# A change to a kernel

A Trainium2 kernel in raw Bass. Each change is traced through the code before it is run; then its result is given, and at the end why.

## The inputs

From the reference program:

~~~python
kernel_name = 'mk_xattn_ffn_d1_seqx_r4_6728f7'
~~~

The reference program's inputs, by name, type and shape:

~~~text
x: float32 [4, 1024, 256]
ctx_1024: float32 [4, 64, 256]
L0_xattn_Wq: float32 [256, 256]
L0_xattn_bq: float32 [256]
L0_xattn_Wk: float32 [256, 256]
L0_xattn_bk: float32 [256]
L0_xattn_Wv: float32 [256, 256]
L0_xattn_bv: float32 [256]
L0_ffn_gate_w: float32 [256, 8]
L0_ffn_w1: float32 [8, 256, 1024]
L0_ffn_w2: float32 [8, 1024, 256]
~~~

## The kernel

This version passes the check below. Parts that the changes do not touch are left out, as marked.

~~~python
from contextlib import ExitStack
import concourse.bass as bass
from concourse import mybir
F32 = mybir.dt.float32
F32R = mybir.dt.float32r
F16 = mybir.dt.float16
I32 = mybir.dt.int32
I16 = mybir.dt.int16
ALU = mybir.AluOpType
ACT = mybir.ActivationFunctionType
AX = mybir.AxisListType
P = 128
# ... lines 13 to 17 left out
def build(nc, x, xT, ctxT_in, Wq, WkT, Wv, WvT, bv, small, w1, w2, out):
    B, T, C = x.shape
# ... lines 20 to 22 left out
    TC = T // P
    NC = B * TC
    KC = C // P
    HC = H // P
    GT = 4
    NG = NC // GT
    GB = TC // GT
    LB = CAP // P
    UB = 2
    NU = B // UB
    NL = UB * LB
# ... lines 34 to 38 left out
    BITS, RB = 15, 3
    KT = 2 ** RB - 1
    ROUNDS = BITS // RB
    HB = B // 2
    EX = E + 1
    SX = S + EX
    CX = C + EX
    VX = CX + 1
# ... lines 47 to 58 left out
    with ExitStack() as stack:
        def sb(name, shape, dt):
            return stack.enter_context(nc.sbuf_tensor(name, shape, dt))
        def sem(name):
            return stack.enter_context(nc.semaphore(name))
        bank = [stack.enter_context(nc.psum_tensor(f"bank{i}", [P, 512], F32)) for i in range(4)]
        wide = stack.enter_context(nc.psum_tensor("wide", [P, 4, 512], F32))
# ... lines 66 to 68 left out
        before = sb("before", [P, P], F16)
# ... lines 70 to 113 left out
        rinv = sb("rinv", [P, GT], F32)
# ... lines 115 to 159 left out
        xg = [sb(f"xg{g}", [P, NL, CX], F32) for g in range(NU)]
# ... lines 161 to 170 left out
        x_loaded = [sem(f"x_loaded{g}") for g in range(NG)]
        xT_loaded = [sem(f"xT_loaded{g}") for g in range(NG)]
# ... lines 173 to 195 left out
        attended = sem("attended")
        rinv_ready = sem("rinv_ready")
        extra_ready = sem("extra_ready")
# ... lines 199 to 209 left out
        normed = sem("normed")
        gexp = sem("gexp")
        steps_set = sem("steps_set")
# ... lines 213 to 216 left out
        key_ready = [sem(f"key_ready{h}") for h in range(2)]
# ... lines 218 to 240 left out
        block_ready = sem("block_ready")
# ... lines 242 to 245 left out
        own_set = sem("own_set")
# ... lines 247 to 253 left out
        w2_split = sem("w2_split")
        gathered = [sem(f"gathered{g}") for g in range(NU)]
# ... lines 256 to 261 left out
        x_split = sem("x_split")
# ... lines 263 to 266 left out
        h_split = sem("h_split")
        ff2_done = sem("ff2_done")
# ... lines 269 to 279 left out
        HALF = NC // 2
# ... lines 281 to 286 left out
        def attended_bank(g, i):
            if g == NG - 2:
                return bank[i] if i < 3 else wide[:, 0]
            if g == NG - 1:
                return wide[:, i + 1] if i < 3 else bank[3]
            return wide[:, i]
# ... lines 293 to 302 left out
        def first_list(h):
            return bank[5 - 2 * h][:, 0:HB * NL]
# ... lines 305 to 318 left out
        def y_tile(i):
            return bank[4 + i]
        def rows_done(g, e, i):
            return NL * (NU * e + g) + i + 1
        FIRST = NL // 2
        UF = FIRST * P
        def first_bank(k, rest):
            return bank[(4 if rest else 6) + k][:, 0:UF]
        def gathered_rows(g, e):
            return 16 * NL * (e + 1) - (16 * FIRST if g == 0 else 0)
# ... lines 329 to 341 stand in the diff
            return x_all[:].rearrange("p b c d -> p (b c) d")[:, bass.ts(g, GT), 0:C]
        def extra_cols(g):
            return x_all[:].rearrange("p b c d -> p (b c) d")[:, bass.ts(g, GT), C:CX]
# ... lines 345 to 351 left out
        def _(sp):
# ... lines 353 to 358 left out
            for g in range(NG):
# ... lines 360 to 370 left out
            def store_rows(g):
                sp.wait_ge(x1_ready, GT * (g + 1))
                sp.dma_start(out_g[:, g // GB, g % GB], xcols(g)).then_inc(rows_stored[g // (NG // 2)], 16)
# ... lines 374 to 379 left out
            for g in range(NG):
                if g == NG - 3:
                    sp.wait_ge(scored, NG)
# ... lines 383 to 388 left out
            def load_next(e, last):
                if not last:
                    sp.wait_ge(w2_split, HC * (e + 1))
                    if is_first(e):
                        sp.wait_ge(gathered[1], gathered_rows(1, e))
# ... lines 394 to 398 left out
            sp.wait_ge(rows_added, 16 * NU * NL * E)
        @block.gpsimd
        def _(pool):
# ... lines 402 to 408 left out
            pool.memset(wvT[:, :, CX:VX], 0.0).then_inc(consts, 1)
            pool.memset(bv_ext[:, CX:VX], 1.0).then_inc(consts, 1)
# ... lines 411 to 422 left out
            pool.memset(over[:, :, :, KT:], 0.0).then_inc(steps_set, 1)
            for r in range(ROUNDS):
                step = 2 ** (BITS - RB * (r + 1))
                pool.iota(step_bits[:, r], [[step, KT], [0, E]], base=step, channel_multiplier=0).then_inc(steps_set, 1)
            pool.iota(first_cand[:], [[2 ** (BITS - RB), KT], [0, HB * E]], base=2 ** (BITS - RB),
                      channel_multiplier=0).then_inc(steps_set, 1)
# ... lines 429 to 451 left out
            def gather(g, first=0):
                keep_wait(pool, pool_passed)
                for i in range(NL):
                    at = bass.IndirectOffsetOnAxis(ap=gidx[:, g * NL + i:g * NL + i + 1], axis=0)
                    pool.indirect_dma_start(out=xg[g][:, i, :], out_offset=None, in_=xn_dram,
                                            in_offset=at).then_inc(first_gathered if i < first else gathered[g], 16)
            def scatter(g, e):
                for i in range(NL):
                    pool.wait_ge(y_ready, NL + rows_done(g, e, i))
# ... lines 461 to 464 left out
            pool.memset(own[:], 0.0).then_inc(own_set, 1)
            pool.memset(own_first[:], 0.0).then_inc(own_set, 1)
            pool.wait_ge(own_set, 2)
            for b in range(B):
                at = slice(b * SL, (b + 1) * SL)
                pool.memset(own[at, b], 1.0).then_inc(own_set, 1)
                pool.memset(own_base[at, :], float(b * T)).then_inc(own_set, 1)
            pool.wait_ge(own_set, 2 + 2 * B)
            for b in range(HB):
                at = slice(b * SF, (b + 1) * SF)
                pool.memset(own_first[at, b], 1.0).then_inc(own_set, 1)
                for h in range(2):
                    pool.memset(base_first[at, h:h + 1], float((h * HB + b) * T)).then_inc(own_set, 1)
            for h in range(2):
                pool.wait_ge(rows_stored[h], 16 * (NG // 2))
            pool.sem_inc(settled, 1)
            pool.wait_ge(own_set, 2 + 2 * B + 3 * HB)
# ... lines 482 to 488 left out
            for j in range(HC):
                pool.wait_ge(w2_hi, j + 1)
                pool.tensor_tensor(w2lo[:, j], w2raw[:, j], w2hi[:, j].bitcast(F32), ALU.subtract).then_inc(w2_split, 1)
# ... lines 492 to 494 left out
            def expert(e, last):
# ... lines 496 to 505 left out
                if not last:
                    pool.wait_ge(rows_added, 16 * NU * NL * (e + 1))
# ... lines 508 to 510 left out
        def _(act):
# ... lines 512 to 515 left out
            def keys():
                act.wait_ge(small_loaded, 16)
                act.wait_ge(folded, 1)
                act.activation(kT[:, 0], bank[3][:, 0:256], ACT.Identity, bias=bk_sb[:, 0:1]).then_inc(kT0_ready, 1)
# ... lines 520 to 526 left out
            def folded_values():
# ... lines 528 to 530 left out
                act.activation(bv_ext[:, C:CX], wide[0:1, 2, 64:64 + EX], ACT.Copy).then_inc(wvT_ready, 1)
            def values(q):
                src = (wide[:, 0], bank[2])[q]
                act.wait_ge(folded, 8 + q)
                act.activation(v_sb[:, 2 * q], src[0:S, 0:VX], ACT.Copy).then_inc(v_ready, 1)
                act.activation(v_odd[S:P, q], src[S:P, 0:VX], ACT.Copy).then_inc(v_ready, 1)
            def copy_turned(g):
                act.wait_ge(prb_turned, g + 1)
                wait_count(act, attended, g - 1)
                act.activation(prbT[g % 2][:], bank[3][0:S, :], ACT.Copy).then_inc(prbT_ready, 1)
            def exponentials(g):
                act.wait_ge(score_ready, g + 1)
                act.activation(extra_cols(g), score_bank(g)[:, :, S:SX], ACT.Copy).then_inc(extra_ready, 1)
# ... lines 544 to 548 left out
            def squares(g):
                wait_count(act, squared, GT * g)
                for i in range(GT):
                    act.wait_ge(x1_ready, GT * g + i + 1)
                    act.activation(sq[:, i, :], xcols(g)[:, i, :], ACT.Square, bias=extra_cols(g)[:, i, E:EX],
                                   scale=-1.0 / CS, accum_out=columns_of(ss2, g)[:, i:i + 1]).then_inc(squared, 1)
# ... lines 555 to 558 left out
            copy_turned(0)
            values(0)
            exponentials(1)
            for g in range(NG - 2):
                if g > 0:
                    squares(g - 1)
                copy_turned(g + 1)
                exponentials(g + 2)
                if g == 1:
                    values(1)
            def gate_exp(lo, hi, n):
# ... lines 570 to 579 stand in the diff
                    a = act.activation(xcols(g)[:, i, :], xcols(g)[:, i, :], ACT.Identity, bias=m[:, i:i + 1],
                                       scale=rs[:, i:i + 1])
                a.then_inc(xn2_ready, 1)
            def keep_probabilities(h):
# ... lines 584 to 592 stand in the diff
            normalise(2)
            normalise(3)
            act.wait_ge(rows_stored[1], 16 * (NG // 2))
            act.wait_ge(nb2_ready, 2)
            keep_probabilities(1)
            with act.Fori(NG // 2, NG) as g:
# ... lines 599 to 609 left out
            def x_part(g, k, n, src=2):
                act.wait_ge(xg_turned, n)
                act.activation(xhi[g][:, k], bank[src][:], ACT.Copy).then_inc(x_hi, 1)
            def gelu(s, n, last):
                width = part(s, last)[3]
                act.wait_ge(ff1_done, n + 1)
                if not (isinstance(n, int) and n < 2):
                    act.wait_ge(h_split, n - 1)
                act.activation(hraw[s % 2][:, 0:width], bank[s % 2][:, 0:width], ACT.Gelu).then_inc(gelu_done, 1)
# ... lines 619 to 635 left out
                act.wait_ge(xg_turned, k + 1)
                act.activation(xhi[0][:, k, UF:UT], first_bank(k, True), ACT.Copy).then_inc(x_hi, 1)
            gelu(0, 0, False)
# ... lines 639 to 645 stand in the diff
                        x_part(0, s - next_step(e), 2 * NU * (e + 1) + s - next_step(e) + 1)
                    if s == 0:
                        act.wait_ge(ff1_done, ST * e + 2)
# ... lines 649 to 655 left out
                    if s > HC and not last:
                        j = s - HC - 1
                        act.wait_ge(ff2_done, (HC - 1) * (NU * e + 1) + j + 1)
# ... lines 659 to 661 left out
                    if s % HC == HC - 1:
                        if last and s >= HC:
                            half_of = (s - HC) // HC
                            y_rows(1, e, last, half_of * NL // 2, (half_of + 1) * NL // 2)
                        else:
                            y_rows(s // HC, e, last, 0, NL)
            run_experts(act, expert)
        @block.tensor
        def _(pe):
            def turn(dst, src, ident=identf):
                return pe.transpose(dst, src, ident[:])
# ... lines 673 to 709 left out
            def values(q):
# ... lines 711 to 713 left out
                pe.matmul(dst[:, 0:VX], ones_row[:], bv_ext[:], start=False, stop=True).then_inc(folded, 1)
            def keep_warm(dst, n):
                for _ in range(n):
                    turn(dst[:, 0:P], identf[:])
            def scores(g):
                pe.wait_ge(xT_loaded[g], 16)
                wait_count(pe, score_ready, g - 1)
                wait_count(pe, extra_ready, g - 1)
# ... lines 722 to 733 left out
            def attend(g):
                pe.wait_ge(prbT_ready, g + 1)
                if g == NG - 2:
                    pe.wait_ge(score_ready, NG)
                    pe.wait_ge(extra_ready, NG)
                elif g == NG - 1:
                    pe.wait_ge(x1_ready, GT * (NG - 2))
                    pe.wait_ge(prbT_ready, NG)
                else:
                    wait_count(pe, x1_ready, GT * g)
                for i in range(GT):
# ... lines 745 to 748 left out
                    if g >= NG - 2 and i == GT // 2 - 1:
                        t.then_inc(attended, 1)
                t.then_inc(attended, 1)
# ... lines 752 to 775 left out
            def count(h, q, n):
                pe.wait_ge(over_ready[h][q], n + 1)
                for c in range(q * HT, (q + 1) * HT):
                    t = pe.matmul(counts(h), over[:, h, c].rearrange("p k n -> p (k n)"), onesb[:, 0:1],
                                  start=(c == 0), stop=(c == TC - 1), skip_group_check=True)
                if q == 1:
                    t.then_inc(counted[h], 1)
            def raise_floor(h, n):
                r = n % ROUNDS
                pe.wait_ge(reached_ready[h], n + 1)
                pe.matmul(floors(h), reached[0:NQ, h:h + 1].to_broadcast([NQ, P]), raise_by[0:NQ, r],
                          start=(r == 0), stop=True, skip_group_check=True).then_inc(raised[h], 1)
            pe.wait_ge(raise_ready, ROUNDS)
            pe.wait_ge(steps_set, ROUNDS + 2)
            def first_half(n):
                count(0, 0, n)
                count(0, 1, n)
                raise_floor(0, n)
            def second_half(n):
                count(1, 0, n)
                count(1, 1, n)
                raise_floor(1, n)
            def both_counted(n, m):
                count(0, 0, n)
                count(0, 1, n)
                count(1, 0, m)
                raise_floor(0, n)
                count(1, 1, m)
            def both_raised(n, m):
                count(0, 0, n)
                count(0, 1, n)
                raise_floor(1, m)
                raise_floor(0, n)
# ... lines 809 to 815 left out
            def list_first(h):
                pe.wait_ge(first_tok_ready, h + 1)
                for c in range(TC):
                    if c % HT == 0:
                        pe.wait_ge(first_onehot, 2 * h + 1 + c // HT)
# ... lines 821 to 846 stand in the diff
                o = bases(E - 1)
                pe.matmul(o, before[:], sums, start=True, stop=False, skip_group_check=True)
                pe.matmul(o[:, :, 1], onesb[:], sums[:, :, 0], start=False, stop=True,
                          skip_group_check=True).then_inc(ranked, 1)
            def list_expert(e):
                pe.wait_ge(tok_ready, e)
                pe.wait_ge(onehot_ready, e)
                for c in range(TC):
                    t = pe.matmul(bank[3][:, 0:B * NB], onehot[:, :, :, c].rearrange("p b s -> p (b s)"),
# ... lines 856 to 866 stand in the diff
                if j == 0:
                    pe.wait_ge(x_hi, 2 * NU * e + 2 * (g + 1))
# ... lines 869 to 873 left out
                for w, xx in ((w1hi, xhi), (w1lo, xhi), (w1hi, xlo)):
                    if j == 0 and xx is xlo:
                        pe.wait_ge(x_split, 2 * NU * e + 2 * (g + 1))
                    for k in range(KC):
                        t = pe.matmul(bank[s % 2][:, 0:width], w[:, j, k, :], xx[g][:, k, cols], start=(m == 0), stop=(m == 5))
                        m += 1
                t.then_inc(ff1_done, 1)
            def ff2_tile(s, i, e, last):
# ... lines 882 to 902 left out
            def ff2(s, n, e, last):
                g, j, cols, width = part(s, last)
                if g == 0:
                    pe.wait_ge(w2_split, HC * e + j + 1)
                pe.wait_ge(h_split, n + 1)
# ... lines 908 to 911 left out
                if j < HC - 1:
                    t.then_inc(ff2_done, 1)
            def first_turn(k, rest):
                for i in range(FIRST):
                    t = turn(first_bank(k, rest)[:, i * P:(i + 1) * P],
                             xg[0][:, i + (FIRST if rest else 0), k * P:(k + 1) * P])
# ... lines 918 to 920 left out
            def first_high(s, rest):
                cols = first_cols(rest)
                pe.wait_ge(w1_split, s + 1)
                for w in (w1hi, w1lo):
                    for k in range(KC):
                        pe.matmul(bank[s][:, cols], w[:, s, k, :], xhi[0][:, k, cols], start=(w is w1hi and k == 0), stop=False)
            def first_low(s, rest):
                cols = first_cols(rest)
                for k in range(KC):
                    pe.wait_ge(x_split if rest else first_split, k + 1)
                    t = pe.matmul(bank[s][:, cols], w1hi[:, s, k, :], xlo[0][:, k, cols], start=False, stop=(k == KC - 1))
# ... lines 932 to 934 left out
                first_turn(k, False)
            keep_warm(bank[4], 4)
# ... lines 937 to 956 stand in the diff
                for s in (b, c, z):
                    ff1(s, ST * e + s, e, True)
                for s in (o, a, b, c):
                    pe.wait_ge(h_split, ST * e + s + 1)
                    ff2_tile(s, NL - 2, e, True)
                ff2_tile(o, NL - 1, e, True)
                pe.wait_ge(h_split, ST * e + z + 1)
                ff2_tile(z, NL - 2, e, True).then_inc(tile_done, 1)
                for s in (a, b, c, z):
                    t = ff2_tile(s, NL - 1, e, True)
                t.then_inc(tile_done, 1)
            def expert(e, last):
                steps = steps_of(last)
                for s in range(steps):
# ... lines 971 to 996 stand in the diff
                        pe.wait_ge(gathered[0], gathered_rows(0, e + 1))
                    if s in (next_step(e), next_step(e) + 1) and not last:
                        turn_rows(0, s - next_step(e), 2 * NU * (e + 1) + s - next_step(e))
# ... lines 1000 to 1005 stand in the diff
            dve.wait_ge(consts, N_CONST)
            dve.tensor_reduce(same_pair[0:NQ], identf[0:NQ, 0:NQ].rearrange("p (k n) -> p n k", k=KT), AX.X,
                              ALU.add).then_inc(pair_ready, 1)
            dve.wait_ge(pair_ready, 1)
            for r in range(ROUNDS):
# ... lines 1011 to 1046 left out
            def invert_sums(g):
                dve.wait_ge(attended, g + 1)
                wait_count(dve, x1_ready, GT * g)
                dve.reciprocal(rinv[:].unsqueeze(2), wide[:, :, CX:VX]).then_inc(rinv_ready, 1)
            def residual(g, i):
                dve.scalar_tensor_tensor(out=rows_of(g)[:, i, :], in0=attended_bank(g, i)[:, 0:CX], scalar=rinv[:, i:i + 1],
                                         in1=rows_of(g)[:, i, :], op0=ALU.mult, op1=ALU.add).then_inc(x1_ready, 1)
            def add_attended(g):
                dve.wait_ge(extra_ready, g + 1)
# ... lines 1056 to 1072 stand in the diff
            def under_max(lo, hi, n):
                dve.wait_ge(soft, 3 * n + 1)
                dve.tensor_tensor(logits[:, lo:hi], gate_cols(lo, hi), gmax[:, lo:hi].unsqueeze(2).to_broadcast([P, hi - lo, E]),
# ... lines 1076 to 1084 left out
            def sum_probs(lo, hi, n):
                dve.wait_ge(gexp, n + 1)
                dve.tensor_reduce(gsum[:, lo:hi], prob[:].rearrange("p b c e -> p (b c) e")[:, lo:hi], AX.X, ALU.add).then_inc(normed, 1)
            def invert_sum(lo, hi, n):
                dve.wait_ge(normed, 3 * n + 1)
                dve.reciprocal(gmax[:, lo:hi], gsum[:, lo:hi]).then_inc(normed, 1)
            def over_sum(lo, hi, n):
                pr = prob[:].rearrange("p b c e -> p (b c) e")[:, lo:hi]
                dve.wait_ge(normed, 3 * n + 2)
                dve.tensor_tensor(pr, pr, gmax[:, lo:hi].unsqueeze(2).to_broadcast([P, hi - lo, E]),
                                  ALU.mult).then_inc(normed, 1)
# ... lines 1096 to 1103 left out
            for g in range(NG - 2):
                scale_scores(g + 2)
                row_max(g + 2)
                if g + 4 < NG:
                    tile_stats(g + 4)
                if g == NG - 3:
                    gate_max(0, HALF, 0)
                    under_max(0, HALF, 0)
                    dve.wait_ge(rstd2, 1)
# ... lines 1113 to 1121 stand in the diff
                return ap.rearrange("p c b e -> p c (b e)")
            def prob_bits(h):
                return half(prob, h).bitcast(I32).rearrange("p b c e -> p c b e")
            def compare(h, q, n):
                if n % ROUNDS:
                    dve.wait_ge(cand_ready[h], n - n // ROUNDS)
                tried = cand[:, h] if n % ROUNDS else first_cand[:]
                chunks = slice(q * HT, (q + 1) * HT)
                full = [P, HT, KT, HB * E]
                dve.tensor_tensor(over[:, h, chunks, 0:KT], pairs(key[:, h])[:, chunks].unsqueeze(2).to_broadcast(full),
                                  tried.rearrange("p k b e -> p k (b e)").unsqueeze(1).to_broadcast(full),
                                  ALU.is_ge).then_inc(over_ready[h][q], 1)
            def keep_reached(h, n):
                dve.wait_ge(counted[h], n + 1)
                dve.tensor_scalar(reached[0:NQ, h:h + 1], counts(h)[0:NQ], float(CAP), None, ALU.is_ge).then_inc(reached_ready[h], 1)
            def candidates(h, n):
                full = [P, KT, HB, E]
                dve.wait_ge(raised[h], n)
                dve.tensor_tensor(cand[:, h], floors(h).rearrange("p (b e) -> p b e", b=HB).unsqueeze(1).to_broadcast(full),
                                  step_bits[:, n % ROUNDS].unsqueeze(2).to_broadcast(full), ALU.add).then_inc(cand_ready[h], 1)
            def first_half(n):
                if n:
                    candidates(0, n)
                compare(0, 0, n)
                compare(0, 1, n)
# ... lines 1147 to 1150 left out
            def upper_bits(h):
                dve.tensor_scalar(upper[:, h], prob_bits(h), BITS, None, ALU.logical_shift_right).then_inc(upper_ready, 1)
            def first_key(h):
                dve.wait_ge(upper_ready, h + 1)
                dve.tensor_copy(flat(key[:, h]), flat(upper[:, h])).then_inc(key_ready[h], 1)
            def lower_bits(h):
                dve.tensor_scalar(lower[:, h], prob_bits(h), 2 ** BITS - 1, None, ALU.bitwise_and).then_inc(lower_ready, 1)
# ... lines 1158 to 1170 left out
            def second_key(h):
                dve.wait_ge(above_ready[h], 2)
                dve.tensor_scalar(flat(key[:, h]), flat(above_found[:, h]), float(2 ** BITS - 1), -1.0, ALU.min,
                                  ALU.max).then_inc(key_ready[h], 1)
            def shift_found(h):
                dve.wait_ge(above_ready[h], 1)
                dve.tensor_scalar(half(found, h), half(found, h), BITS, None, ALU.logical_shift_left).then_inc(found_ready, 1)
# ... lines 1178 to 1196 left out
            def place_rows(h):
                dve.wait_ge(first_summed, h + 1)
                dve.wait_ge(first_ranked, h + 1)
                dve.tensor_tensor(rows_first(place_first, h), rows_first(upto_first, h),
                                  first_bases(h).rearrange("p m b -> p (m b)").unsqueeze(2).to_broadcast([P, 2 * HB, TC]),
                                  ALU.add).then_inc(first_placed, 1)
            def place_masked(h):
                dve.wait_ge(first_placed, 3 * h + 1)
                dve.tensor_tensor(flat_first(place_first, h), flat_first(place_first, h), flat_first(mask_first, h),
                                  ALU.mult).then_inc(first_placed, 1)
            def slot_rows(h):
                pl = place_first[:, h].rearrange("p m b c -> p m (b c)")
                dve.wait_ge(first_placed, 3 * h + 2)
                dve.scalar_tensor_tensor(out=pairs_first(slot_any, h), in0=pl[:, 0], scalar=-1.0, in1=pl[:, 1],
                                         op0=ALU.add, op1=ALU.add).then_inc(first_placed, 1)
            def block_rows(h):
                dve.wait_ge(first_placed, 3 * h + 3)
                dve.tensor_scalar(pairs_first(block_of, h), pairs_first(slot_any, h), SF.bit_length() - 1, None,
                                  ALU.logical_shift_right).then_inc(first_blocks, 1)
                dve.tensor_scalar(pairs_first(slot_of, h), pairs_first(slot_any, h), SF - 1, None,
                                  ALU.bitwise_and).then_inc(first_blocks, 1)
# ... lines 1218 to 1222 left out
            def token_rows(h):
                full = [P, HB, NL, TC]
                dve.wait_ge(first_blocks, 2 * (h + 1))
                dve.tensor_tensor(in_first[:], block_no[:, 0:NL].unsqueeze(1).to_broadcast(full),
                                  half(block_of[:, 0], h).unsqueeze(2).to_broadcast(full), ALU.is_equal).then_inc(first_tok_found, 1)
                hot_rows(h, 0)
                dve.wait_ge(first_tok_found, h + 1)
                dve.tensor_tensor(val_first[:], in_first[:], tok_no[:, 0:NL].unsqueeze(1).to_broadcast(full),
                                  ALU.mult).then_inc(first_tok_ready, 1)
                hot_rows(h, 1)
            def own_rows(h):
                dve.wait_ge(first_listed, h + 1)
                dve.scalar_tensor_tensor(out=tok_first[:, h].rearrange("p i b -> p b i"),
                                         in0=first_list(h).rearrange("p (b i) -> p b i", i=NL), scalar=base_first[:, h:h + 1],
                                         in1=own_first[:], op0=ALU.add, op1=ALU.mult).then_inc(first_own, 1)
            def index_rows(h):
                dve.wait_ge(first_own, h + 1)
                dve.tensor_reduce(gidx[:, h * NL:(h + 1) * NL], tok_first[:, h], AX.X, ALU.max).then_inc(gidx_ready, 1)
# ... lines 1241 to 1254 left out
            def index_list(e):
                dve.wait_ge(listed, e)
                dve.scalar_tensor_tensor(out=own_tok[:].rearrange("p l b -> p b l"),
                                         in0=bank[3][:, 0:B * NB].rearrange("p (b l) -> p b l", b=B), scalar=own_base[:, 0:1],
# ... lines 1259 to 1261 left out
            def x_rest_part(g, k, n, src=2):
                dve.wait_ge(x_hi, n)
                dve.tensor_tensor(xlo[g][:, k], bank[src][:], xhi[g][:, k].bitcast(F32), ALU.subtract).then_inc(x_split, 1)
            def prob_column(g, e):
                dve.tensor_copy(pcol[g][:].unsqueeze(2), xg[g][:, :, C:C + E][:, :, bass.ds(e, 1)]).then_inc(pcol_ready, 1)
            def split_h(s, n, last=False):
                width = part(s, last)[3]
                dve.wait_ge(gelu_done, n + 1)
                dve.tensor_copy(hhi[h_at(s, last)][:, 0:width], hraw[s % 2][:, 0:width]).then_inc(h_hi, 1)
                dve.wait_ge(h_hi, n + 1)
                dve.tensor_tensor(hlo[h_at(s, last)][:, 0:width], hraw[s % 2][:, 0:width],
                                  hhi[h_at(s, last)][:, 0:width].bitcast(F32), ALU.subtract).then_inc(h_split, 1)
            def w2_rest(j, n):
                dve.wait_ge(w2_hi, n + 1)
                dve.tensor_tensor(w2lo[:, j], w2raw[:, j], w2hi[:, j].bitcast(F32),
                                  ALU.subtract).then_inc(w2_split, 1)
            def add_halves(g, e):
                for i in range(NL):
# ... lines 1280 to 1369 stand in the diff
            compare(1, 1, 5)
            keep_reached(1, 5)
            candidates(1, 6)
            compare(1, 0, 6)
            compare(1, 1, 6)
            keep_reached(1, 6)
# ... lines 1376 to 1385 stand in the diff
                dve.tensor_tensor(xlo[0][:, k, cols], first_bank(k, rest), xhi[0][:, k, cols].bitcast(F32),
# ... lines 1387 to 1411 stand in the diff
                                      found[:].bitcast(F32).rearrange("p b e -> p e b")[:, 1:E].unsqueeze(3).to_broadcast(
                                          [P, E - 1, B, TC]), op).then_inc(masks, 1)
            def sum_rest():
# ... lines 1415 to 1418 left out
            def place_rest():
# ... lines 1420 to 1437 left out
                dve.tensor_scalar(slots(block_of), slots(slot_any), SL.bit_length() - 1, None,
                                  ALU.logical_shift_right).then_inc(block_ready, 1)
                dve.tensor_scalar(slots(slot_of), slots(slot_any), SL - 1, None, ALU.bitwise_and).then_inc(block_ready, 1)
            def expert(e, last):
                for s in range(steps_of(last)):
# ... lines 1443 to 1457 stand in the diff
                        dve.wait_ge(gathered[0], gathered_rows(0, e))
                        prob_column(0, e)
                    if s == 5 and not is_first(e) or s == 6 and is_first(e):
                        dve.wait_ge(gathered[1], gathered_rows(1, e))
# ... lines 1462 to 1473 left out
                    if s in (next_step(e), next_step(e) + 1) and not last:
                        x_rest_part(0, s - next_step(e), 2 * NU * (e + 1) + s - next_step(e) + 1)
                    if s == 11 and not last:
                        dve.wait_ge(y_ready, NL + rows_done(0, e, NL - 1))
# ... lines 1478 to 1488 left out
def layout(inputs):
# ... lines 1490 to 1494 left out
    B, T, C = x.shape
    KC, TC = C // P, T // P
# ... lines 1497 to 1526 left out
~~~

## The check

Each version is built for the chip and then run in the instruction-level simulator with its race detector on. The run must end, and the outputs must be finite and agree with the reference within bounds. A version can fail by a data race, a semaphore race, a deadlock, NaN or inf, wrong values, a read of memory that it has not written, or a refusal by the build. The simulator fills memory that was never written with NaN and refuses most reads of bytes that still belong to an earlier tile.

## Change 1, to the kernel above

~~~diff
--- before.py
+++ after.py
@@ -329,13 +329,13 @@
         def is_first(e):
             return isinstance(e, int) and e == 0
         def next_step(e):
-            return 11 if is_first(e) else 10
+            return 12 if is_first(e) else 10
         def list_step(e):
-            return 6 if is_first(e) else 3
+            return 7 if is_first(e) else 3
         def index_step(e):
-            return 7 if is_first(e) else 6
+            return 8 if is_first(e) else 6
         def turn_step(e):
-            return 5 if is_first(e) else 1
+            return 6 if is_first(e) else 1
         def columns_of(ap, g):
             return ap[:, bass.ts(g, GT)]
         def xcols(g):
@@ -570,10 +570,6 @@
                 act.wait_ge(soft, 3 * (n + 1))
                 pr = prob[:].rearrange("p b c e -> p (b c) e")[:, lo:hi]
                 act.activation(pr, pr, ACT.Exp).then_inc(gexp, 1)
-            gate_exp(0, HALF, 0)
-            copy_turned(NG - 1)
-            for g in range(NG - 3, NG):
-                squares(g)
             def normalise(g):
                 m, rs = columns_of(nb2, g), columns_of(rs2, g)
                 for i in range(GT):
@@ -584,9 +580,14 @@
                 act.wait_ge(normed, 3 * (h + 1))
                 act.activation(half(x_all, h)[:, :, :, C:C + E].rearrange("p b c e -> p (b c) e"),
                                half(prob, h).rearrange("p b c e -> p (b c) e"), ACT.Copy).then_inc(xn2_ready, 1)
+            gate_exp(0, HALF, 0)
+            copy_turned(NG - 1)
+            squares(NG - 3)
             act.wait_ge(rows_stored[0], 16 * (NG // 2))
             act.wait_ge(nb2_ready, 1)
             normalise(0)
+            squares(NG - 2)
+            squares(NG - 1)
             gate_exp(HALF, NC, 1)
             normalise(1)
             keep_probabilities(0)
@@ -639,7 +640,10 @@
             gelu(1, 1, False)
             def expert(e, last):
                 for s in range(steps_of(last)):
-                    if s in (turn_step(e), turn_step(e) + 1):
+                    if s == turn_step(e) and is_first(e):
+                        for k in range(KC):
+                            x_part(1, k, 3 + k, 2 + k)
+                    if s in (turn_step(e), turn_step(e) + 1) and not is_first(e):
                         k = s - turn_step(e)
                         x_part(1, k, 2 * NU * e + 3 + k)
                     if s in (next_step(e), next_step(e) + 1) and not last:
@@ -821,26 +825,28 @@
                     t = pe.matmul(first_list(h), hot_first[:, :, :, c].rearrange("p b s -> p (b s)"),
                                   val_first[:, :, :, c].rearrange("p b l -> p (b l)"), start=(c == 0), stop=(c == TC - 1))
                 t.then_inc(first_listed, 1)
-            for n in range(3):
+            for n in range(5):
                 first_half(n)
-            both_counted(3, 0)
-            both_raised(4, 0)
-            count(1, 0, 1)
-            count(1, 1, 1)
-            both_raised(5, 1)
-            both_counted(6, 2)
-            both_raised(7, 2)
-            both_counted(8, 3)
-            both_raised(9, 3)
-            count(1, 0, 4)
+            count(0, 0, 5)
+            count(0, 1, 5)
+            count(1, 0, 0)
+            raise_floor(0, 5)
+            count(1, 1, 0)
+            both_raised(6, 0)
+            both_counted(7, 1)
+            both_raised(8, 1)
+            both_counted(9, 2)
+            raise_floor(1, 2)
             rank_first(0)
-            count(1, 1, 4)
-            raise_floor(1, 4)
+            count(1, 0, 3)
+            count(1, 1, 3)
             list_first(0)
-            for n in range(5, 8):
-                second_half(n)
-                if n < 7:
-                    keep_warm(bank[4], 3)
+            raise_floor(1, 3)
+            second_half(4)
+            keep_warm(bank[4], 3)
+            second_half(5)
+            keep_warm(bank[4], 3)
+            second_half(6)
             def rank_rest():
                 pe.wait_ge(summed, 1)
                 sums = upto[:, 1:E, :, :, TC - 1]
@@ -856,11 +862,10 @@
                                   tok_val[:, :, :, c].rearrange("p b l -> p (b l)"),
                                   start=(c == 0), stop=(c == TC - 1))
                 t.then_inc(listed, 1)
-            def turn_rows(g, k, n, src=None):
-                if src is None:
-                    pe.wait_ge(x_split, n)
+            def turn_rows(g, k, n, src=2):
+                pe.wait_ge(x_split, n)
                 for i in range(NL):
-                    t = turn(bank[src or 2][:, i * P:(i + 1) * P], xg[g][:, i, k * P:(k + 1) * P])
+                    t = turn(bank[src][:, i * P:(i + 1) * P], xg[g][:, i, k * P:(k + 1) * P])
                 t.then_inc(xg_turned, 1)
             def ff1(s, n, e, last=False):
                 g, j, cols, width = part(s, last)
@@ -937,20 +942,21 @@
             pe.wait_ge(first_hi, KC)
             first_high(0, False)
             first_high(1, False)
-            count(1, 0, 8)
-            count(1, 1, 8)
+            count(1, 0, 7)
+            count(1, 1, 7)
             pe.wait_ge(gathered[0], gathered_rows(0, 0))
             for k in range(KC):
                 first_turn(k, True)
             first_low(0, False)
             first_low(1, False)
-            raise_floor(1, 8)
+            raise_floor(1, 7)
             pe.wait_ge(x_hi, KC)
             first_high(0, True)
             first_high(1, True)
             first_low(0, True).then_inc(ff1_done, 1)
             first_low(1, True).then_inc(ff1_done, 1)
-            second_half(9)
+            count(1, 0, 8)
+            count(1, 1, 8)
             TAIL = 5
             def last_rows(e, steps):
                 o, a, b, c, z = range(steps - TAIL, steps)
@@ -971,26 +977,35 @@
                     if last and s == steps - TAIL:
                         last_rows(e, steps)
                         break
-                    turned_late = is_first(e) and s == turn_step(e) + 1
-                    if s == 1 and is_first(e):
+                    if s == 2 and is_first(e):
                         rank_first(1)
-                    if s == 2 and is_first(e):
+                    if s == 3 and is_first(e):
                         list_first(1)
-                    if s == 4 and is_first(e):
+                    if s == 5 and is_first(e):
                         rank_rest()
-                    if turned_late:
-                        turn_rows(1, 1, 3)
-                        list_expert(1)
-                        ff2(s, s, e, last)
+                    if s == turn_step(e) and is_first(e):
+                        for i in range(NL):
+                            if i == NL // 2:
+                                pe.wait_ge(gathered[1], gathered_rows(1, e))
+                                turn_rows(1, 0, KC)
+                                pe.wait_ge(block_ready, 1)
+                                turn_rows(1, 1, KC, 3)
+                            if i == 0:
+                                pe.wait_ge(w2_split, s + 1)
+                                pe.wait_ge(h_split, s + 1)
+                            t = ff2_tile(s, i, e, last)
+                        t.then_inc(ff2_done, 1)
                     if s + 2 < steps:
                         ff1(s + 2, ST * e + s + 2, e, last)
                     elif not last:
                         ff1(s + 2 - ST, ST * e + s + 2, e + 1)
-                    if turned_late:
+                    if s == turn_step(e) and is_first(e):
                         continue
+                    if s in (0, 1) and is_first(e):
+                        raise_floor(1, 8 + s)
                     if s == turn_step(e):
                         pe.wait_ge(gathered[1], gathered_rows(1, e))
-                    if s in (turn_step(e), turn_step(e) + 1):
+                    if s in (turn_step(e), turn_step(e) + 1) and not is_first(e):
                         k = s - turn_step(e)
                         turn_rows(1, k, 2 * NU * e + 2 + k)
                     if s == next_step(e) and not last:
@@ -1000,6 +1015,9 @@
                     if s == list_step(e) and not last:
                         list_expert(e + 1)
                     ff2(s, ST * e + s, e, last)
+                    if s == 0 and is_first(e):
+                        count(1, 0, 9)
+                        count(1, 1, 9)
             run_experts(pe, expert)
         @block.vector
         def _(dve):
@@ -1056,17 +1074,16 @@
                 dve.wait_ge(rinv_ready, g + 1)
                 for i in range(GT):
                     residual(g, i)
-            def add_late(g):
+            def invert_late(g, h):
                 n, late = GT // 2, g - (NG - 2)
                 dve.wait_ge(extra_ready, g + 1)
                 dve.wait_ge(x1_ready, GT * g)
-                for h in range(2):
-                    dve.wait_ge(attended, g + late + h + 1)
-                    for i in range(h * n, (h + 1) * n):
-                        dve.reciprocal(rinv[:, i:i + 1], attended_bank(g, i)[:, CX:VX]).then_inc(rinv_ready, 1)
-                    for i in range(h * n, (h + 1) * n):
-                        dve.wait_ge(rinv_ready, NG - 2 + GT * late + i + 1)
-                        residual(g, i)
+                dve.wait_ge(attended, g + late + h + 1)
+                for i in range(h * n, (h + 1) * n):
+                    dve.reciprocal(rinv[:, i:i + 1], attended_bank(g, i)[:, CX:VX]).then_inc(rinv_ready, 1)
+            def add_late(g, i):
+                dve.wait_ge(rinv_ready, NG - 2 + GT * (g - (NG - 2)) + i + 1)
+                residual(g, i)
             def gate_max(lo, hi, n):
                 dve.wait_ge(x1_ready, hi)
                 dve.tensor_reduce(gmax[:, lo:hi], gate_cols(lo, hi), AX.X, ALU.max).then_inc(soft, 1)
@@ -1113,9 +1130,8 @@
                     scale_logits(0, HALF, 0)
                     mean_bias(0, HALF)
                 invert_sums(g)
-                add_attended(g)
-            add_late(NG - 2)
-            add_late(NG - 1)
+                if g < NG - 3:
+                    add_attended(g)
             def flat(ap):
                 return ap.rearrange("p c b e -> p (c b e)")
             def pairs(ap):
@@ -1280,90 +1296,109 @@
                     dve.wait_ge(y_low, rows_done(g, e, i))
                     dve.scalar_tensor_tensor(out=ysb[g][:, i, :], in0=y_tile(i)[:, 0:C], scalar=pcol[g][:, i:i + 1],
                                              in1=ysb[g][:, i, :], op0=ALU.mult, op1=ALU.add).then_inc(y_ready, 1)
+            mid, late, end = NG - 3, NG - 2, NG - 1
+            dve.wait_ge(extra_ready, mid + 1)
+            dve.wait_ge(rinv_ready, mid + 1)
+            residual(mid, 0)
             sum_probs(0, HALF, 0)
+            residual(mid, 1)
             invert_sum(0, HALF, 0)
+            residual(mid, 2)
             over_sum(0, HALF, 0)
-            dve.wait_ge(steps_set, ROUNDS + 2)
+            residual(mid, 3)
             dve.wait_ge(normed, 3)
             upper_bits(0)
+            invert_late(late, 0)
             first_key(0)
+            add_late(late, 0)
+            add_late(late, 1)
+            dve.wait_ge(steps_set, ROUNDS + 2)
             dve.wait_ge(key_ready[0], 1)
             first_half(0)
+            invert_late(late, 1)
+            add_late(late, 2)
+            keep_reached(0, 0)
+            add_late(late, 3)
+            first_half(1)
+            invert_late(end, 0)
+            add_late(end, 0)
+            keep_reached(0, 1)
+            add_late(end, 1)
+            first_half(2)
+            invert_late(end, 1)
+            add_late(end, 2)
+            keep_reached(0, 2)
+            add_late(end, 3)
+            first_half(3)
             gate_max(HALF, NC, 1)
-            keep_reached(0, 0)
+            keep_reached(0, 3)
             under_max(HALF, NC, 1)
+            first_half(4)
             dve.wait_ge(rstd2, 5)
             scale_logits(HALF, NC, 1)
-            first_half(1)
-            sum_probs(HALF, NC, 1)
+            keep_reached(0, 4)
             mean_bias(HALF, NC)
-            keep_reached(0, 1)
-            invert_sum(HALF, NC, 1)
-            first_half(2)
-            over_sum(HALF, NC, 1)
-            dve.wait_ge(normed, 6)
-            upper_bits(1)
-            keep_reached(0, 2)
-            first_key(1)
-            first_half(3)
-            dve.wait_ge(key_ready[1], 1)
-            compare(1, 0, 0)
-            keep_reached(0, 3)
-            compare(1, 1, 0)
-            first_half(4)
-            keep_reached(1, 0)
             lower_bits(0)
-            keep_reached(0, 4)
-            candidates(1, 1)
             take_floor(0, ROUNDS, found)
             above(0)
-            lower_bits(1)
+            sum_probs(HALF, NC, 1)
             with_lower(0)
-            compare(1, 0, 1)
+            invert_sum(HALF, NC, 1)
             second_key(0)
-            compare(1, 1, 1)
+            over_sum(HALF, NC, 1)
             dve.wait_ge(key_ready[0], 2)
             compare(0, 0, 5)
             compare(0, 1, 5)
+            dve.wait_ge(normed, 6)
+            upper_bits(1)
+            keep_reached(0, 5)
+            first_key(1)
+            shift_found(0)
+            first_half(6)
+            dve.wait_ge(key_ready[1], 1)
+            compare(1, 0, 0)
+            keep_reached(0, 6)
+            compare(1, 1, 0)
+            first_half(7)
+            keep_reached(1, 0)
+            keep_reached(0, 7)
+            candidates(1, 1)
+            compare(1, 0, 1)
+            first_half(8)
+            compare(1, 1, 1)
+            keep_reached(0, 8)
+            lower_bits(1)
+            first_half(9)
             keep_reached(1, 1)
-            shift_found(0)
-            keep_reached(0, 5)
+            keep_reached(0, 9)
             candidates(1, 2)
-            first_half(6)
             compare(1, 0, 2)
-            keep_reached(0, 6)
-            compare(1, 1, 2)
-            first_half(7)
-            keep_reached(1, 2)
-            keep_reached(0, 7)
-            candidates(1, 3)
-            first_half(8)
-            compare(1, 0, 3)
-            keep_reached(0, 8)
-            compare(1, 1, 3)
-            first_half(9)
-            keep_reached(1, 3)
-            keep_reached(0, 9)
-            candidates(1, 4)
             take_floor(0, 2 * ROUNDS, last_bits)
             whole_floor(0)
             mask_rows(0)
-            compare(1, 0, 4)
+            compare(1, 1, 2)
             sum_rows(0)
-            compare(1, 1, 4)
             place_rows(0)
+            keep_reached(1, 2)
             place_masked(0)
             slot_rows(0)
+            candidates(1, 3)
+            block_rows(0)
+            compare(1, 0, 3)
+            token_rows(0)
+            compare(1, 1, 3)
+            dve.wait_ge(own_set, 2 + 2 * B + 3 * HB)
+            own_rows(0)
+            keep_reached(1, 3)
+            index_rows(0)
+            candidates(1, 4)
+            compare(1, 0, 4)
+            compare(1, 1, 4)
             keep_reached(1, 4)
-            block_rows(0)
-            token_rows(0)
             take_floor(1, ROUNDS, found)
             above(1)
             with_lower(1)
-            dve.wait_ge(own_set, 2 + 2 * B + 3 * HB)
-            own_rows(0)
             second_key(1)
-            index_rows(0)
             shift_found(1)
             dve.wait_ge(key_ready[1], 2)
             compare(1, 0, 5)
@@ -1376,10 +1411,6 @@
             candidates(1, 7)
             compare(1, 0, 7)
             compare(1, 1, 7)
-            keep_reached(1, 7)
-            candidates(1, 8)
-            compare(1, 0, 8)
-            compare(1, 1, 8)
             def first_rest(k, rest):
                 cols = slice(UF, UT) if rest else slice(0, UF)
                 dve.wait_ge(x_hi if rest else first_hi, k + 1)
@@ -1387,25 +1418,24 @@
                                   ALU.subtract).then_inc(x_split if rest else first_split, 1)
             first_rest(0, False)
             first_rest(1, False)
-            keep_reached(1, 8)
+            keep_reached(1, 7)
             first_rest(0, True)
             first_rest(1, True)
             dve.sem_inc(y_ready, NL)
+            candidates(1, 8)
+            compare(1, 0, 8)
+            compare(1, 1, 8)
+            keep_reached(1, 8)
+            split_h(0, 0)
             candidates(1, 9)
             compare(1, 0, 9)
             compare(1, 1, 9)
+            split_h(1, 1)
             keep_reached(1, 9)
-            split_h(0, 0)
             take_floor(1, 2 * ROUNDS, last_bits)
             whole_floor(1)
             mask_rows(1)
             sum_rows(1)
-            split_h(1, 1)
-            place_rows(1)
-            place_masked(1)
-            slot_rows(1)
-            block_rows(1)
-            token_rows(1)
             def mark_rest():
                 for m, op in ((0, ALU.is_gt), (1, ALU.is_equal)):
                     dve.tensor_tensor(mask[:, 1:E, m], prob[:].rearrange("p b c e -> p e b c")[:, 1:E],
@@ -1443,15 +1473,24 @@
                     if s == 0 and not is_first(e):
                         w2_rest(HC - 1, HC * e + HC - 1)
                     if s == 1 and is_first(e):
+                        place_rows(1)
+                        place_masked(1)
+                        slot_rows(1)
+                        block_rows(1)
+                        token_rows(1)
+                    if s == 2 and is_first(e):
                         own_rows(1)
                         index_rows(1)
+                    if s == 3 and is_first(e):
                         mark_rest()
-                    if s == 2 and is_first(e):
                         sum_rest()
-                    if s in (turn_step(e), turn_step(e) + 1):
+                    if s == turn_step(e) and is_first(e):
+                        for k in range(KC):
+                            x_rest_part(1, k, 3 + k, 2 + k)
+                    if s in (turn_step(e), turn_step(e) + 1) and not is_first(e):
                         k = s - turn_step(e)
                         x_rest_part(1, k, 2 * NU * e + 3 + k)
-                    if s == 3 and is_first(e):
+                    if s == 4 and is_first(e):
                         place_rest()
                         dve.wait_ge(block_ready, 2)
                     if s == 3:
~~~

### Trace

1. Hunks in diff order.
 - Step helpers: for the first expert, next/list/index/turn steps go 11→12, 6→7, 7→8, 5→6.
 - ACT: `gate_exp(0, HALF, 0)` and `copy_turned(NG - 1)` move below the definitions; `squares(NG - 2)` and `squares(NG - 1)` follow `normalise(0)`.
 - ACT expert: both `x_part(1, k, 3 + k, 2 + k)` in one step, from bank[2] and bank[3].
 - PE selection rounds: a new interleaving of `count`, `raise_floor`, `rank_first(0)`, `list_first(0)` (over_ready, counted, reached_ready, raised).
 - PE `turn_rows`: always waits on x_split; the destination bank is a parameter.
 - PE after the gather: rounds 7 and 8 in place of 8 and 9; round 9 goes into the expert.
 - PE expert: rank and list calls one step later; a split `ff2_tile` loop at the turn step.
 - DVE `add_late` is split into `invert_late` and `add_late(g, i)` (rinv, attended, x1_ready).
 - DVE prologue loop: the last `add_attended` becomes loose residuals.
 - DVE rounds reordered; second-half placement moves into the expert.

2. ACT order. Group numbers can stay symbolic. Could `squares(NG - 3)` starve? It waits for x1_ready up to GT * (NG - 2), which is met by `residual(mid, 3)`. On DVE the only ACT result needed before that is gexp ≥ 1 in `sum_probs(0, HALF, 0)`, and `gate_exp(0, HALF, 0)` is now first on ACT in this stretch. `normalise(0)` waits for nb2_ready 1; where that is incremented is not printed. The printed part shows no cycle here.

3. Late residuals. With late = NG-2, `invert_late(late, 0)` waits for attended ≥ NG-1, then `invert_late(late, 1)` for NG; for end the values are NG+1 and NG+2. `attend(NG - 2)` and `attend(NG - 1)` increment twice each, so the totals run to NG+2. `attend(NG - 1)` needs x1_ready GT*(NG-2), met by `residual(mid, 3)`, and prbT_ready NG, met by `copy_turned(NG - 1)`. Does rinv get overwritten while still read? `dve.wait_ge(x1_ready, GT * g)` covers the previous group's residuals. That closes it.

4. PSUM under the late residuals. DVE now reads bank[2], the wide banks and bank[3] while PE runs `count(0, ...)`. The banks of `counts(0)` and `floors(0)` are in left-out lines, so nothing can be said about a collision there.

5. Rounds of half 0, n = 0 to 4. PE runs `first_half(n)`: two counts, then `raise_floor(0, n)`. DVE runs `first_half(n)` and `keep_reached(0, n)`. For n = 0, `compare` uses first_cand with no raised wait. For n = 1, `candidates(0, 1)` waits for raised[0] ≥ 1, which `raise_floor(0, 0)` gives after `keep_reached(0, 0)`. For n = 4, raised[0] ≥ 4 comes from rounds 0 to 3. After `keep_reached(0, 4)` PE raises once more, and raised[0] stands at 5. counted[0] = 5, over_ready[0][0] = over_ready[0][1] = 5, over_ready[1][*] = 0. No trouble up to here.

6. Round 5. ROUNDS = 15 // 3 = 5, so `n % ROUNDS` is 0 and no candidates are needed. DVE issues `compare(0, 0, 5)` and `compare(0, 1, 5)`, so over_ready[0][*] becomes 6. PE passes `count(0, 0, 5)` and `count(0, 1, 5)`, and counted[0] becomes 6. DVE goes on: `upper_bits(1)`, `keep_reached(0, 5)` (counted[0] ≥ 6, met; reached_ready[0] = 6), `first_key(1)`, `shift_found(0)`.

7. Next on both queues. PE's next call is `count(1, 0, 0)`, whose first line is `pe.wait_ge(over_ready[h][q], n + 1)`: over_ready[1][0] ≥ 1. The printed increment of that semaphore is in `compare(1, 0, n)`, and the first such call on DVE is `compare(1, 0, 0)`. Where does it stand? The new order is `first_half(6)`, `dve.wait_ge(key_ready[1], 1)`, `compare(1, 0, 0)`. So DVE must first get through `first_half(6)`.

8. `first_half(6)` begins with `if n: candidates(0, n)`, and `candidates` has `dve.wait_ge(raised[h], n)`, so raised[0] ≥ 6. Rounds 0 to 4 gave 5. The sixth increment is the one in `raise_floor(0, 5)`. On PE that call follows `count(1, 0, 0)`: the diff's lines read `count(0, 1, 5)`, `count(1, 0, 0)`, `raise_floor(0, 5)`.
 So PE holds at over_ready[1][0] ≥ 1 with `raise_floor(0, 5)` behind it, and DVE holds at raised[0] ≥ 6 with `compare(1, 0, 0)` behind it.

9. Can anything break the ring? Could raised[0] have an extra increment? `raise_floor` adds one per call and five calls precede. Could `compare(1, ...)` run earlier on DVE? The new list from `first_half(0)` to `shift_found(0)` holds only half-0 compares, and `first_key(1)` increments key_ready, not over_ready. Could PE run the raise ahead of the blocked matmul? The Trainium skill says MATMULs start and complete in program order and only weight loads are pulled ahead. VectorE is strict FIFO. The ring stands.
 For contrast, the removed DVE lines put `compare(1, 0, 0)` before `keep_reached(0, 3)` and the next `first_half(4)`, matching the old `both_counted(3, 0)`. The new PE list puts the half-1 count one round sooner than the new DVE list delivers it.

10. Later calls, briefly. `both_raised(6, 0)` on PE also expects `keep_reached(1, 0)` before `raise_floor(0, 6)`, while DVE runs `first_half(7)`, needing raised[0] ≥ 7, before `keep_reached(1, 0)`. The same one-round shift would block again. In the expert, `count(1, 0, 9)` after ff2 of step 0 meets `compare(1, 0, 9)` after `split_h(0, 0)`, with `raise_floor(1, 8)` issued before that ff2; the order agrees.
 The turn step uses bank[2] and bank[3] with x_split ≥ KC and block_ready ≥ 1; the banks' other readers are partly unseen.

11. Weighing. The wait ring between PE's `count(1, 0, 0)` and DVE's `candidates(0, 6)` is certain on every schedule, since both queues are in order and each needed increment lies behind the other's wait. A bank clash in the late residuals would come earlier in time but rests on unseen lines. The forecast is a deadlock in round 5/6 of the selection.

Verdict before the run: it deadlocks (chance of passing: 3 in 100).

### Result

The version deadlocked.

~~~text
DeadlockException: Deadlock detected!
simulate(): machine quiescent with 59 timeline(s) still parked — deadlock:
  core 0 I-109: parked on SemWait { wait: SyncWait { sync_type: semaphore, id: 214, ant_name: Some("w2_split"), wait_mode: sem_ge_imm, wait_value: Some(8), wait_reg: None }, receive_overhead_ns: 0 }
  core 0 I-1633: parked on SemWait { wait: SyncWait { sync_type: semaphore, id: 176, ant_name: Some("over_ready1_0"), wait_mode: sem_ge_imm, wait_value: Some(1), wait_reg: None }, receive_overhead_ns: 29 }
~~~

## Trying a fix

Step 8 found it: I-1633 is `count(1, 0, 0)` parked on `over_ready1_0` at 1. The `w2_split` line is downstream. The tensor list must follow the vector order: pairs (6, 0) to (9, 1), then `rank_first(0)` before `raise_floor(1, 2)`, because `place_rows(0)` precedes `keep_reached(1, 2)`.

~~~diff
--- before.py
+++ after.py
@@ -826,17 +826,14 @@
                                   val_first[:, :, :, c].rearrange("p b l -> p (b l)"), start=(c == 0), stop=(c == TC - 1))
                 t.then_inc(first_listed, 1)
-            for n in range(5):
+            for n in range(6):
                 first_half(n)
-            count(0, 0, 5)
-            count(0, 1, 5)
-            count(1, 0, 0)
-            raise_floor(0, 5)
-            count(1, 1, 0)
-            both_raised(6, 0)
-            both_counted(7, 1)
-            both_raised(8, 1)
-            both_counted(9, 2)
+            both_counted(6, 0)
+            both_raised(7, 0)
+            both_counted(8, 1)
+            both_raised(9, 1)
+            count(1, 0, 2)
+            count(1, 1, 2)
+            rank_first(0)
             raise_floor(1, 2)
-            rank_first(0)
             count(1, 0, 3)
             count(1, 1, 3)
~~~

Every tensor wait from round 5 of half 0 to round 3 of half 1 now has its vector increment ahead of any vector wait on a later raise. Each half still gets ten counts and ten raises. The remaining risk is what the deadlock hid: `list_first(0)` now stands between raises of half 1 in possibly shared banks, and the first expert's step shifts and `bank[3]` turn rest partly on left-out lines. Chance of passing: 72 in 100.

The patched version passed the check.

The pass confirms the re-paired tensor list as a whole; it was not run on a chip. The patch cures the ring and adds no wait. On the tensor queue the counts of half 1's rounds 0 and 1 move from half 0's rounds 5 and 7 to its rounds 6 and 8, and those of round 2 move from round 9 to after `raise_floor(0, 9)`, where the vector list has them. Moving `rank_first(0)` was not tested alone: its body is left out, so that ring is likely, as is calling `w2_split` downstream. The check asked for no other change.

## Why change 1 failed

The deciding rule comes from the code's waits and increments, with in-order queues from the Trainium skill's TensorE page: a wait on one in-order queue must not stand before the increment that the other queue needs in order to reach this wait's own increment. Before the change both lists mixed half 1 in at the same round, `both_counted(3, 0)` against `compare(1, 0, 0)` ahead of `first_half(4)`. A chip would hang too, since the semaphore waits are the program's own.

The trace in hindsight. The forecast was right, by the real cause; steps 6 to 8 decided it.

Step 2 is false where it says "the only ACT result needed before that is gexp ≥ 1". `dve.wait_ge(extra_ready, mid + 1)` also waits for ACT; the `exponentials` calls that supply it stand earlier on that queue, so it starves nothing.

Step 10's second ring at `both_raised(6, 0)` is real by the code but was not reached, being behind the first. The patched version lacks it: `both_raised(7, 0)` follows `raise_floor(0, 6)`. Step 10 did not name the likely ring at `rank_first(0)`, which the change queued behind `raise_floor(1, 2)`.

Step 4 rested on left-out lines. The patched version leaves those residuals alone and passes the simulator's check, which does not by itself settle whether a chip could meet a bank clash there. Step 2's `nb2_ready` increment is also unprinted.

To carry over. When one or both of two in-order queues that feed each other are re-interleaved, write the two lists side by side. For each wait on either list, and not only the first on a newly mixed-in chain, check that the increment it needs does not stand behind a wait on something queued after that wait.
